# A change to a kernel

A Trainium2 kernel in raw Bass for eight cores. Each change is traced through the code before it is run; then its result is given, and at the end why.

## The inputs

The reference program's inputs, by name, type and shape, before any split over the cores:

~~~text
L0_attn_x: float32 [8, 256, 128]
L0_attn_W_q: float32 [128, 128]
L0_attn_W_k: float32 [128, 128]
L0_attn_W_v: float32 [128, 128]
L0_ffn_Wr1: float32 [128, 64]
L0_ffn_br1: float32 [64]
L0_ffn_ln_scale: float32 [64]
L0_ffn_ln_bias: float32 [64]
L0_ffn_Wr2: float32 [64, 8]
L0_ffn_br2: float32 [8]
L0_ffn_W1: float32 [8, 128, 1024]
L0_ffn_b1: float32 [8, 1024]
L0_ffn_W2: float32 [8, 512, 128]
L0_ffn_b2: float32 [8, 128]
L1_attn_conv1_w: float32 [512, 1, 5]
L1_attn_conv1_b: float32 [512]
L1_attn_conv2_w: float32 [128, 4, 5]
L1_attn_conv2_b: float32 [128]
L1_attn_ln0_g: float32 [128]
L1_attn_ln0_b: float32 [128]
L1_attn_Wq: float32 [4, 128, 128]
L1_attn_bq: float32 [4, 128]
L1_attn_Wk: float32 [4, 128, 128]
L1_attn_bk: float32 [4, 128]
L1_attn_Wv: float32 [4, 128, 128]
L1_attn_bv: float32 [4, 128]
L1_attn_lnA_g: float32 [4, 128]
L1_attn_lnA_b: float32 [4, 128]
L1_attn_W1: float32 [128, 512]
L1_attn_b1: float32 [512]
L1_attn_W2: float32 [512, 128]
L1_attn_b2: float32 [128]
L1_attn_ln2_g: float32 [128]
L1_attn_ln2_b: float32 [128]
L1_ffn_w1_w: float32 [512, 128]
L1_ffn_w1_s: float32 [512]
L1_ffn_w2_w: float32 [512, 128]
L1_ffn_w2_s: float32 [512]
L1_ffn_h1_w: float32 [512, 512]
L1_ffn_h1_s: float32 [512]
L1_ffn_h2_w: float32 [512, 512]
L1_ffn_h2_s: float32 [512]
L1_ffn_w3_w: float32 [128, 512]
L1_ffn_w3_s: float32 [128]
~~~

## The kernel

This version passes the check below. Parts that the changes do not touch are left out, as marked.

~~~python
from contextlib import ExitStack
import numpy as np
import concourse.bass as bass
from concourse import mybir
F32 = mybir.dt.float32
F32R = mybir.dt.float32r
ALU = mybir.AluOpType
ACT = mybir.ActivationFunctionType
AX = mybir.AxisListType
P = 128
CORES, N, D = 8, 256, 128
T = N // P
E, F = 8, 512
FC = F // P
R = D // 2
L = 4
HEADS = 16
HD = D // HEADS
TAPS, PAD = 5, 2
# ... lines 20 to 22 left out
SLOTS = 5
YB = 3
# ... lines 25 to 28 left out
EARLY = 2
LAG = 2
C1_PE, C1_VEC, C1_POOL = (0, 3), 1, 2
GELU_ORDER = (1, 0, 2, 3)
# ... lines 33 to 46 left out
SECOND = Cols(("wq", D), ("x_t", T * D), ("ident", P))
ROUTER = Cols(("wr1", R), ("br1", R), ("r_g", 1), ("r_b", 1), ("wr2", E), ("number", E),
              ("e_b1", 2 * FC * E), ("e_b2", EARLY * D))
EXPERT = Cols(("w1", 2 * F), ("w2", FC * D))
TERN = Cols(("w12", 2 * F), ("h1", FC * F), ("h2", FC * F), ("w3", FC * D))
TERN_CUTS = TERN["w3"].start // TERN_CUT
# ... lines 53 to 59 stand in the diff
class Steps:
    def __init__(self, sem, *steps):
        self.sem, self.first, self.count, self.n = sem, {}, dict(steps), 0
        for name, count in steps:
            assert name not in self.first
            self.first[name] = self.n
            self.n += count
    def after(self, name, k=0):
        return self.first[name] + k + 1
def abreast(names):
    return [(n, t) for n in names for t in range(T)]
def in_turn(names):
# ... lines 72 to 79 stand in the diff
    return [("sumF", T), ("k0", 1), ("nF0", 1), ("k1", 1), ("nF1", 1)] if i < L else [("lastF", T)]
def build(nc, a, out):
    ctx = ExitStack()
    with ctx:
        def sb(name, shape, dt=F32):
            return ctx.enter_context(nc.sbuf_tensor(name, shape, dt))
        def sem(name):
            return ctx.enter_context(nc.semaphore(name))
        bank = [ctx.enter_context(nc.psum_tensor(f"bank{i}", [P, 512], F32)) for i in range(8)]
        first = sb("first", [P, FIRST.n])
        second = sb("second", [P, SECOND.n])
# ... lines 91 to 94 left out
        late = sb("late", [P, LATE.n])
        att_w = sb("att_w", [P, ATT.n])
        rows = sb("rows", [1, ROWS.n])
        ident = second[:, SECOND["ident"]]
        x_t = second[:, SECOND["x_t"]].rearrange("p (t d) -> p t d", t=T)
        def col(name, k=0):
            at = LATE[name].start + k
            return late[:, at:at + 1]
        def tokens(v):
            return v.rearrange("p (t d) -> p t d", t=T)
        def tile(t):
            return slice(t * P, (t + 1) * P)
        mean_of = sb("mean_of", [P, P])
        minus_half = sb("minus_half", [P, 2 * T])
        ones = sb("ones", [P, P])
# ... lines 110 to 116 stand in the diff
        hF = sb("hF", [P, N])
        q_t = sb("q_t", [P, T, D])
        k_sb = hF[:].rearrange("p (t d) -> p t d", t=T)
        ssq = sb("ssq", [P, 2, T])
        rn = sb("rn", [P, 2, T])
        kv_t = sb("kv_t", [P, T, D])
        sum_t = sb("sum_t", [P, T, D])
# ... lines 124 to 135 left out
        both = sb("both", [P, T, E])
# ... lines 137 to 148 left out
        diag1 = sb("diag1", [P, len(C1_PE) * TAPS, P])
# ... lines 150 to 154 left out
        tap2 = [tap[:, TAPS + n if TAPS + n < 2 * FC else n, :] for n in range(len(POOL2) * 2)]
# ... lines 156 to 159 left out
        gain_w, shift_w = (in_slots(SLOTS - 2, 2 * L, 2 * D)[:, n * L:(n + 1) * L, :] for n in range(2))
        q_w = in_slots(SLOTS - 2, 3 * L, 2 * D)[:, 2 * L:, :]
        kv_w = in_slots(0, L, 4 * D)
        kv_p = in_slots(2, T, 2 * D)
        sumF = in_slots(2, 3 * T, D)[:, 2 * T:, :]
        xhat = sb("xhat", [P, T, D])
        f_bias = sb("f_bias", [P, D])
        nF = sb("nF", [P, N])
        q_bias = sb("q_bias", [P, 2 * L])
        kg = sb("kg", [P, T, D])
        kc = sb("kc", [P, T, D])
        ks = sb("ks", [P, T, D])
        qg = sb("qg", [P, N])
# ... lines 173 to 175 left out
        kmh = sb("kmh", [P, HEADS])
        kr0 = sb("kr0", [P, D])
        kvm = sb("kvm", [P, D])
        z = sb("z", [P, T * HEADS])
# ... lines 180 to 189 left out
        w2_got = [sem(f"w2_got{e}") for e in range(2)]
        tern_got, late_got, att_got, rows_got = sem("tern_got"), sem("late_got"), sem("att_got"), sem("rows_got")
        out_put = sem("out_put")
# ... lines 193 to 199 stand in the diff
        mix_act = Steps(sem("mix_act"), ("k2", T), ("k", T), ("q2", T), ("q", T), ("x1hi", 1), ("x1F", 1))
        mix_vec = Steps(sem("mix_vec"), ("clipk", T), ("kv0", 1), ("clipq", 1), ("kv1", 1),
                        *norm_steps(before=("gated", "sum")), ("x1lo", 1))
        mix_pool = Steps(sem("mix_pool"), ("rk", T), ("rq", 1), ("rstd", 1))
        w1_hi, w1_lo, first_lo, one_row = sem("w1_hi"), sem("w1_lo"), sem("first_lo"), sem("one_row")
        blank_set, b2_got, y_set = sem("blank_set"), sem("b2_got"), sem("y_set")
        route_pe = Steps(sem("route_pe"), ("h", 1), ("hT", 1), ("logit", 1), ("blank", 1))
        route_act = Steps(sem("route_act"), ("gelu", 1), ("lead", 1))
        route_vec = Steps(sem("route_vec"), ("hidden", 1), ("stats", T), ("aggr", T), ("norm", T), ("best", T), ("which", T),
                          ("less", 1), ("whichf", 1), ("first", T), ("apart", T), ("both", T), ("twice", T), ("weight", 1))
        route_pool = Steps(sem("route_pool"), ("rstd", 1))
# ... lines 211 to 213 left out
        x2_vec = Steps(sem("x2_vec"), *norm_steps())
        x2_pool = Steps(sem("x2_pool"), ("rstd", 1), ("x2b", 1))
        tern_hi, tern_lo = sem("tern_hi"), sem("tern_lo")
        pool2 = [at for j in GELU_ORDER for at in POOL2.get(j, ())]
        conv_pe = Steps(sem("conv_pe"), ("T", T), ("T_vec", 1), ("tap1", len(C1_PE)), ("sum", T), *handed_pe(0))
        conv_act = Steps(sem("conv_act"), ("x2F", T), ("tap", TAPS),
# ... lines 220 to 235 stand in the diff
            "istats0 iaggr0 igain0 istats1 iaggr1 iapply0 ostats0 igain1 oaggr0 "
            "iapply1 ostats1 oaggr1 oapply0 oapply1").split()]
        ffn_vec = Steps(sem("ffn_vec"), *[(f"{n}{t}", 1) for n, t in ffn_order])
        ffn_pool = Steps(sem("ffn_pool"), ("irstd", T), ("orstd", T))
        ter_pe = Steps(sem("ter_pe"), ("gu", FC), ("h1", FC), ("h2", FC), ("y", T))
        behind = [(n, c) for c in range(FC + 1) for n, c in ((0, c), (1, c - 1)) if 0 <= c < FC]
        ter_act = Steps(sem("ter_act"), ("x3hi", T), *[(("silu", "hAhi")[n] + str(c), 1) for n, c in behind], ("h1", FC), ("h2", FC))
        ter_vec = Steps(sem("ter_vec"), ("x3lo", T), *[(("h", "hAlo")[n] + str(c), 1) for n, c in behind],
                        *[(f"{n}{c}", 1) for c in range(FC) for n in ("hBhi", "hBlo")], ("x3", T), *norm_steps(order=in_turn))
        ter_pool = Steps(sem("ter_pool"), ("rstd", T))
        block = ctx.enter_context(nc.Block())
        def norm_parts(dve, steps, src, eps, ready=None, tag=""):
            def stats(t):
                if ready:
                    ready(t)
                nc.vector.bn_stats(st[eps][:, t, 0:6], src[t]).then_inc(steps.sem, 1)
            def aggr(t):
                dve.wait_ge(steps.sem, steps.after(f"{tag}stats{t}"))
                dve.wait_ge(set_pool.sem, set_pool.after("eps3"))
                nc.vector.bn_aggr(mv[:, :, t], st[eps][:, t, :]).then_inc(steps.sem, 1)
            return {tag + "stats": stats, tag + "aggr": aggr}
# ... lines 257 to 268 stand in the diff
            n = T // steps.count[tag + "rstd"]
# ... lines 270 to 278 stand in the diff
        def hi_products(dst, whi, wlo, xhi, start):
            nc.tensor.matmul(dst, whi, xhi, start=start, stop=False)
            nc.tensor.matmul(dst, wlo, xhi, start=False, stop=False)
        def lo_product(dst, whi, xlo, stop):
            return nc.tensor.matmul(dst, whi, xlo, start=False, stop=stop)
        def stay_warm(dst, n, width=P):
            for _ in range(n):
                nc.tensor.matmul(dst[:, 0:width], mean_of[:], mean_of[:, 0:width], start=True, stop=True)
# ... lines 287 to 292 left out
        turn_bank = [bank[4], bank[3]]
        sum_turned = [bank[4][:, 0:P], bank[3][:, N:N + P]]
        kv_w_bank, q_bias_bank = [bank[5]] + [bank[6]] * (L - 1), bank[2]
        conv_bank, c2_bank, vec_bank, x2_vec_bank = [bank[5], bank[0]], bank[6:8], bank[1], bank[7][:, 0:N + 2 * PAD]
        kv_bank, q_bank, small_bank, kvm_bank = bank[0:2], [bank[2], bank[7]], bank[5], bank[6]
        o_bank, h_bank = q_bank, turn_bank
        kmean, den = small_bank[:, 0:1], small_bank[:, 32:32 + T * HEADS]
# ... lines 300 to 310 left out
        def _(sp):
            sp.dma_start(first[:], a["first"]).then_inc(first_got, 16)
            sp.dma_start(second[:], a["second"]).then_inc(second_got, 16)
# ... lines 314 to 334 left out
        def _(pe):
# ... lines 336 to 339 left out
            pe.wait_ge(set_pool.sem, set_pool.after("mean_of"))
# ... lines 341 to 350 left out
            for t in range(T):
                pe.wait_ge(mix_vec.sem, mix_vec.after(f"kv{t}"))
                mm = nc.tensor.matmul(mean_bank[:, 0:D], mean_of[:], kv_t[:, t, :], start=(t == 0), stop=(t == T - 1))
# ... lines 354 to 356 left out
            def down(s):
# ... lines 358 to 364 left out
                for t in range(T):
                    mm = nc.tensor.matmul(y_bank[e][t], p[:, e % 2, j, tile(t)], expert[:, e % SLOTS, at:at + D],
# ... lines 367 to 369 left out
            def route_h():
                pe.wait_ge(router_got, 16)
                pe.wait_ge(mix_act.sem, mix_act.after("x1F"))
                for t in range(T):
                    mm = nc.tensor.matmul(route_bank[:, t * R:(t + 1) * R], x1F[:, tile(t)], router[:, ROUTER["wr1"]],
                                          start=(t == 0), stop=(t == T - 1))
                mm.then_inc(route_pe.sem, 1)
            def route_turn():
                for t in range(T):
                    pe.wait_ge(route_vec.sem, route_vec.after("norm", t))
                    mm = nc.tensor.transpose(route_bank[0:R, N + t * P:N + (t + 1) * P], hn[:, t, :], ident)
                mm.then_inc(route_pe.sem, 1)
            def route_logits():
                pe.wait_ge(route_act.sem, route_act.after("gelu"))
                pe.wait_ge(one_row, 1)
                for t in range(T):
                    mm = nc.tensor.matmul(route_bank[:, t * E:(t + 1) * E], hT[:, tile(t)], router[0:R + 1, ROUTER["wr2"]],
# ... lines 387 to 440 left out
                pe.wait_ge(set_pool.sem, set_pool.after("centred"))
# ... lines 442 to 464 left out
            q_shifted(range(L // 2))
            pe.wait_ge(kv_kept, 1)
            turn(pe, conv_pe, x2_t, turn_bank, x2_vec)
            for t in range(T):
                mm = nc.tensor.transpose(x2_vec_bank[:, PAD + t * P:PAD + (t + 1) * P], x2_t[:, t, :], ident)
            mm.then_inc(conv_pe.sem, 1)
            q_shifted(range(L // 2, L))
# ... lines 472 to 474 left out
            pe.wait_ge(diags, len(C1_PE) * TAPS + len(PE2))
            pe.wait_ge(set_pool.sem, set_pool.after("x2pad"))
            for n in range(len(C1_PE)):
                for k in range(TAPS):
                    mm = nc.tensor.matmul(conv_bank[n][:, 0:N], diag1[:, n * TAPS + k, :], x2F[:, k:k + N],
                                          start=(k == 0), stop=(k == TAPS - 1))
                mm.then_inc(conv_pe.sem, 1)
            pe.wait_ge(conv_vec.sem, conv_vec.after("tap1", TAPS - 1))
# ... lines 483 to 487 left out
            pe.wait_ge(conv_pool.sem, conv_pool.after("tap2", len(pool2) - 2))
            for t in range(T):
                nc.tensor.matmul(c2_bank[t][:, 0:D], c2P[:, tile(t)], ident, start=False, stop=False)
            pe.wait_ge(conv_vec.sem, conv_vec.after("both"))
            for t in range(T):
                nc.tensor.matmul(c2_bank[t][:, 0:D], c2F[:, 1, tile(t)], ident, start=False, stop=True).then_inc(conv_pe.sem, 1)
# ... lines 494 to 500 stand in the diff
                was_act = att_act[i - 1] if i else conv_act
                pe.wait_ge(q_scaled, i + 1)
                for t in range(T):
                    pe.wait_ge(was_act.sem, was_act.after(f"k{t}"))
                    mm = nc.tensor.matmul(kmean, kg[:, t, :], mean_of[:, 0:1], start=(t == 0), stop=(t == T - 1))
                    if t == T - 1:
                        mm.then_inc(m.sem, 1)
                    pe.wait_ge(was_act.sem, was_act.after(f"nF{t}"))
# ... lines 509 to 514 stand in the diff
                pe.wait_ge(vec.sem, vec.after("v1"))
                pe.wait_ge(vec.sem, vec.after("turned1", 0))
# ... lines 517 to 526 stand in the diff
                mm.then_inc(m.sem, 1)
                pe.wait_ge(vec.sem, vec.after("kvm"))
                for t in range(T):
                    pe.wait_ge(vec.sem, vec.after(f"q{t}", 1))
                    nc.tensor.matmul(o_bank[t][:, 0:D], qc[:, tile(t)], kvm[:], start=True, stop=False)
                    nc.tensor.matmul(o_bank[t][:, 0:D], qs[:, tile(t)], kvm[:], start=False, stop=True).then_inc(m.sem, 1)
                    pe.wait_ge(act.sem, act.after("hF"))
                    nc.tensor.transpose(h_bank[t][:, tile(t)], hF[:, tile(t)], ident).then_inc(m.sem, 1)
                if i + 2 < L:
                    kv_weights(i + 2)
                    early_kv(i + 1, m, act, vec, lambda: kv_biases(i + 2))
                elif i + 1 < L:
                    stay_warm(kvm_bank, 2)
                    early_kv(i + 1, m, act, vec, lambda: stay_warm(kvm_bank, 2))
                else:
                    stay_warm(kvm_bank, 6)
                    pe.wait_ge(vec.sem, vec.after("z"))
                    pe.wait_ge(tern_hi, 1)
# ... lines 545 to 551 stand in the diff
                for c in range(FC):
                    n = t * FC + c
                    if n >= len(up1_bank):
                        pe.wait_ge(ffn_act.sem, ffn_act.after("gelu", n - len(up1_bank)))
                    nc.tensor.matmul(up1_bank[n % len(up1_bank)][:, 0:P], fw1[:, c * P:(c + 1) * P], hF[:, tile(t)],
                                     start=True, stop=True).then_inc(ffn_pe.sem, 1)
            for t in range(T):
                pe.wait_ge(down_set, t + 1)
                for c in range(FC):
                    pe.wait_ge(ffn_act.sem, ffn_act.after("gelu", t * FC + c))
                    mm = nc.tensor.matmul(down_bank[t][:, 0:D], ffh[:, c, tile(t)], fw2[:, c, :], start=False, stop=(c == FC - 1),
                                          skip_group_check=True)
                mm.then_inc(ffn_pe.sem, 1)
            stay_warm(up1_bank[0], 12)
            turn(pe, ffn_pe, x3_t, turn_bank, ffn_vec, "oapply", warm=up1_bank[0])
# ... lines 567 to 576 left out
            for name, dst, hi, lo, got, n in (("h1", h1_bank, hAhi, hAlo, (ter_act, "hAhi"), "hAlo"),
                                              ("h2", h2_bank, hBhi, hBlo, (ter_vec, "hBhi"), "hBlo")):
                pe.wait_ge(tern_lo, TERN_READY[name])
                for k in range(FC - LAST_K):
                    pe.wait_ge(got[0].sem, got[0].after(f"{got[1]}{k}"))
                    for c in range(FC):
                        if (name, k, c) == ("h1", 0, FC - 1):
                            pe.wait_ge(ter_vec.sem, ter_vec.after("h1"))
                        hi_products(dst[c][:, 0:N], tw(thi, name, k, c), tw(tlo, name, k, c), hi[:, k, :], k == 0)
                    pe.wait_ge(ter_vec.sem, ter_vec.after(f"{n}{k}"))
                    for c in range(FC):
                        lo_product(dst[c][:, 0:N], tw(thi, name, k, c), lo[:, k, :], False)
                for c in range(FC):
                    for k in range(FC - LAST_K, FC):
# ... lines 591 to 593 left out
                        mm = lo_product(dst[c][:, 0:N], tw(thi, name, k, c), lo[:, k, :], k == FC - 1)
                    mm.then_inc(ter_pe.sem, 1)
            pe.wait_ge(w3_scaled, 1)
            for t in range(T):
                pe.wait_ge(ter_vec.sem, ter_vec.after("x3", t))
                for k in range(FC):
                    pe.wait_ge(ter_act.sem, ter_act.after("h2", k))
                    mm = nc.tensor.matmul(ty_bank[t][:, 0:D], h2[:, k, tile(t)], w3[:, k, :], start=False, stop=(k == FC - 1),
                                          skip_group_check=True)
                mm.then_inc(ter_pe.sem, 1)
        @block.scalar
        def _(act):
            act.wait_ge(set_pool.sem, set_pool.after("warm"))
# ... lines 607 to 625 left out
            act.wait_ge(mix_pe.sem, mix_pe.after("T", T - 1))
# ... lines 627 to 637 left out
            def set_y(e):
                if e < EARLY:
                    act.wait_ge(router_got, 16)
                    src = router[:, ROUTER["e_b2"].start + e * D:ROUTER["e_b2"].start + (e + 1) * D]
                else:
                    act.wait_ge(b2_got, 16)
                    src = e_b2[:, e - EARLY, :]
# ... lines 645 to 650 left out
                if e < E - 1:
                    at = e // YB % 2 * N
                    dst = tokens((bank[0], bank[1], bank[3])[e % YB][:, at:at + N])
# ... lines 654 to 690 left out
            act.wait_ge(set_pool.sem, set_pool.after("warm"))
# ... lines 692 to 716 left out
                act.wait_ge(conv_pe.sem, conv_pe.after("T", t))
# ... lines 718 to 724 left out
            for j in GELU_ORDER:
                if j in C1_PE:
                    act.wait_ge(conv_pe.sem, conv_pe.after("tap1", C1_PE.index(j)))
                elif j == C1_POOL:
                    act.wait_ge(conv_pool.sem, conv_pool.after("tap1", TAPS - 2))
                else:
                    act.wait_ge(conv_vec.sem, conv_vec.after("tap1", TAPS - 1))
                src = conv_bank[C1_PE.index(j)][:, 0:N] if j in C1_PE else c1F[:, j, inner]
# ... lines 733 to 763 left out
                act.wait_ge(ffn_pe.sem, ffn_pe.after("T", t))
# ... lines 765 to 782 left out
        def _(dve):
# ... lines 784 to 830 left out
            def after(name, k=0):
                dve.wait_ge(route_vec.sem, route_vec.after(name, k))
# ... lines 833 to 844 left out
                dve.wait_ge(route_pool.sem, route_pool.after("rstd"))
# ... lines 846 to 886 left out
            def add(e):
# ... lines 888 to 932 left out
            normalise(dve, x2_vec, [acc[:, t, :] for t in range(T)], x2_t, 1e-5, x2_pool, (last_expert,), added)
            m = conv_vec
            dve.wait_ge(conv_pe.sem, conv_pe.after("T_vec"))
            dve.wait_ge(set_pool.sem, set_pool.after("pads"))
            dve.wait_ge(x2_edges, 2)
            for k in range(TAPS):
                c1, w = c1F[:, C1_VEC, PAD:PAD + N], col("c1_w", C1_VEC * TAPS + k)
                if k == 0:
                    nc.vector.tensor_scalar(c1, x2_vec_bank[:, 0:N], w, None, ALU.mult).then_inc(m.sem, 1)
                else:
                    dve.wait_ge(m.sem, m.after("tap1", k - 1))
                    nc.vector.scalar_tensor_tensor(out=c1, in0=x2_vec_bank[:, k:k + N], scalar=w, in1=c1,
                                                   op0=ALU.mult, op1=ALU.add).then_inc(m.sem, 1)
            dve.wait_ge(q_biased, L)
            at = LATE["bq"].start
            nc.vector.tensor_tensor(q_bias[:, 0:L], q_bias_bank[:, 0:L], late[:, at:at + L], ALU.add).then_inc(m.sem, 1)
            for n, (j, k) in enumerate(VEC2):
                so_far, w = vec_bank[:, (n % 2) * N:(n % 2 + 1) * N], col("c2_w", j * TAPS + k)
                c2 = c2F[:, 0, :] if n == len(VEC2) - 2 else so_far
                dve.wait_ge(conv_act.sem, conv_act.after(f"gelu{j}"))
                if n == 0:
                    nc.vector.tensor_scalar(c2, c1F[:, j, k:k + N], w, col("c2_b"), ALU.mult, ALU.add).then_inc(m.sem, 1)
                elif n == 1:
                    nc.vector.tensor_scalar(c2, c1F[:, j, k:k + N], w, None, ALU.mult).then_inc(m.sem, 1)
                else:
                    dve.wait_ge(m.sem, m.after("tap2", n - 2))
                    nc.vector.scalar_tensor_tensor(out=c2, in0=c1F[:, j, k:k + N], scalar=w, in1=so_far,
                                                   op0=ALU.mult, op1=ALU.add).then_inc(m.sem, 1)
            last = (len(VEC2) - 1) % 2 * N
            dve.wait_ge(m.sem, m.after("tap2", len(VEC2) - 1))
            nc.vector.tensor_tensor(c2F[:, 1, :], vec_bank[:, last:last + N], c2F[:, 0, :], ALU.add).then_inc(m.sem, 1)
            def scaled(i, m, t, part):
                at = slice(part * D, (part + 1) * D)
                nc.vector.scalar_tensor_tensor(out=kv_p[:, t, at], in0=kv_bank[t][:, at], scalar=rs[:, t:t + 1],
                                               in1=kv_w[:, i, (2 + part) * D:(3 + part) * D], op0=ALU.mult, op1=ALU.add).then_inc(m.sem, 1)
# ... lines 968 to 973 stand in the diff
                dve.wait_ge(conv_pe.sem, conv_pe.after("sum", t))
                nc.vector.tensor_tensor(sums[t], c2_bank[t][:, 0:D], x2_t[:, t, :], ALU.add).then_inc(conv_vec.sem, 1)
# ... lines 976 to 982 stand in the diff
                was_act = att_act[i - 1] if i else conv_act
                def in_pairs(v):
                    return v.rearrange("p (a b) -> p a b", b=2)
                def turned_k(t):
                    dve.wait_ge(was_act.sem, was_act.after(f"k{t}"))
                    nc.vector.scalar_tensor_tensor(out=kc[:, t, :], in0=kg[:, t, :], scalar=0.21, in1=cos_t[:, t, :],
                                                   op0=ALU.add, op1=ALU.mult).then_inc(m.sem, 1)
                    nc.vector.scalar_tensor_tensor(out=in_pairs(ks[:, t, :]), in0=in_pairs(kg[:, t, :])[:, :, ::-1], scalar=0.21,
                                                   in1=in_pairs(sin_t[:, t, :]), op0=ALU.add, op1=ALU.mult).then_inc(m.sem, 1)
                def turned_q(t, part):
                    dst, src, at, by = ((qc, qg, "q", "cosF"), (qs, qsg, "qsw", "sinF"))[part]
                    dve.wait_ge(act.sem, act.after(f"{at}{t}"))
                    nc.vector.scalar_tensor_tensor(out=dst[:, tile(t)], in0=src[:, tile(t)], scalar=0.21, in1=late[:, LATE[by]][:, tile(t)],
                                                   op0=ALU.add, op1=ALU.mult).then_inc(m.sem, 1)
                turned_k(0)
                for t in range(T):
# ... lines 999 to 1007 stand in the diff
                nc.vector.tensor_tensor(kvm[:], kvm_bank[:, 0:D], late[:, LATE["headmask"]], ALU.mult).then_inc(m.sem, 1)
                turned_q(1, 0)
                turned_q(1, 1)
                dve.wait_ge(pe.sem, pe.after("den"))
                nc.vector.reciprocal(z[:], den).then_inc(m.sem, 1)
                def divided(t):
                    dve.wait_ge(m.sem, m.after("z"))
                    dve.wait_ge(pe.sem, pe.after(f"o{t}"))
                    nc.vector.tensor_tensor(sums[t].rearrange("p (h e) -> p h e", e=HD), o_bank[t][:, 0:D].rearrange("p (h e) -> p h e", e=HD),
                                            z[:, t * HEADS:(t + 1) * HEADS].unsqueeze(2).to_broadcast([P, HEADS, HD]),
                                            ALU.mult).then_inc(m.sem, 1)
                def with_h(t):
                    dve.wait_ge(m.sem, m.after(f"oz{t}"))
# ... lines 1021 to 1027 stand in the diff
                                        ALU.subtract).then_inc(tern_lo, 1)
# ... lines 1029 to 1035 stand in the diff
                nc.vector.tensor_tensor(down_bank[t][:, 0:D], kg[:, t, :], f_bias[:], ALU.add).then_inc(down_set, 1)
            for n in range(TERN_CUTS - 3):
                split_tern(n)
            m = ffn_vec
# ... lines 1040 to 1042 left out
            def with_gain(t):
                dve.wait_ge(m.sem, m.after(f"iaggr{t}"))
                nc.vector.scalar_tensor_tensor(out=xhat[:, t, :], in0=downs[t], scalar=mv[:, 0, t:t + 1], in1=late[:, LATE["ln2_g"]],
                                               op0=ALU.subtract, op1=ALU.mult).then_inc(m.sem, 1)
            def with_shift(t):
# ... lines 1048 to 1051 left out
                nc.vector.scalar_tensor_tensor(out=sums[t], in0=xhat[:, t, :], scalar=rs[:, t:t + 1], in1=x2b_t[:, t, :],
                                               op0=ALU.mult, op1=ALU.add).then_inc(m.sem, 1)
            def shifted(t):
                dve.wait_ge(m.sem, m.after(f"iapply{t}"))
            def outer(t):
                norm_apply(dve, m, sums, x3_t, ffn_pool, t, "o")
# ... lines 1058 to 1062 left out
            for t in range(T):
                dve.wait_ge(ter_act.sem, ter_act.after("x3hi", t))
                nc.vector.tensor_tensor(x3lo[:, tile(t)], turn_bank[t][:, tile(t)], x3hi[:, tile(t)].bitcast(F32),
                                        ALU.subtract).then_inc(m.sem, 1)
            split_tern(TERN_CUTS - 3)
            for n, c in behind:
                if n == 0:
                    dve.wait_ge(ter_act.sem, ter_act.after(f"silu{c}"))
                    nc.vector.scalar_tensor_tensor(out=ffh[:, c, :], in0=tup_bank[c][:, 0:N], scalar=col("w2_s", c), in1=u[:, c % 2, :],
                                                   op0=ALU.mult, op1=ALU.mult).then_inc(m.sem, 1)
                else:
                    dve.wait_ge(ter_act.sem, ter_act.after(f"hAhi{c}"))
                    nc.vector.tensor_tensor(hAlo[:, c, :], ffh[:, c, :], hAhi[:, c, :].bitcast(F32), ALU.subtract).then_inc(m.sem, 1)
# ... lines 1076 to 1078 left out
            nc.vector.tensor_tensor(w3, w3, late[:, LATE["w3_s"]].unsqueeze(1).to_broadcast([P, FC, D]), ALU.mult).then_inc(w3_scaled, 1)
            for c in range(FC):
# ... lines 1081 to 1083 left out
                nc.vector.tensor_tensor(hBlo[:, c, :], h2[:, c, :], hBhi[:, c, :].bitcast(F32), ALU.subtract).then_inc(m.sem, 1)
# ... lines 1085 to 1089 left out
            normalise(dve, m, [ty_bank[t][:, 0:D] for t in range(T)], o_t, 1e-5, ter_pool, (), last_sum, order=in_turn)
        @block.gpsimd
        def _(pool):
            nc.gpsimd.memset(mean_of[:], 1.0 / N).then_inc(set_pool.sem, 1)
            nc.gpsimd.memset(minus_half[:], -0.5).then_inc(set_pool.sem, 1)
            for stats, m2 in ((st[1e-5], 1e-5 * D), (st[1e-12], 1e-12 * D), (rstat[0], 1e-6 * R)):
                nc.gpsimd.memset(stats[:, :, 6:8], 0.0).then_inc(set_pool.sem, 1)
                nc.gpsimd.memset(stats[:, :, 8:9], m2).then_inc(set_pool.sem, 1)
            nc.gpsimd.memset(ones[:], 1.0).then_inc(set_pool.sem, 1)
            nc.gpsimd.memset(c1F[:], 0.0).then_inc(set_pool.sem, 1)
# ... lines 1100 to 1105 stand in the diff
                nc.gpsimd.tensor_tensor(rn[:, 0, t:t + 1], ssq[:, 0, t:t + 1], minus_half[:, 0:1], ALU.pow).then_inc(mix_pool.sem, 1)
            pool.wait_ge(mix_vec.sem, mix_vec.after("clipq"))
            nc.gpsimd.tensor_tensor(rn[:, 1, :], ssq[:, 1, :], minus_half[:, 0:T], ALU.pow).then_inc(mix_pool.sem, 1)
            def split_w1(e, part):
                pool.wait_ge(w1_hi, 2 * e + part + 1)
                half = slice(F, 2 * F) if part == 0 else slice(0, F)
                nc.gpsimd.tensor_tensor(w1lo[:, e % W1SETS, half], expert[:, e % SLOTS, EXPERT["w1"]][:, half],
                                        w1hi[:, e % W1SETS, half].bitcast(F32), ALU.subtract).then_inc(w1_lo, 1)
            norm_power(pool, mix_pool, mix_vec)
            pool.wait_ge(mix_vec.sem, mix_vec.after(f"apply{T - 1}"))
            for e in range(1, E):
                if e == 2:
                    pool.wait_ge(route_vec.sem, route_vec.after("aggr", T - 1))
                    nc.gpsimd.tensor_tensor(rstat[2][:], rstat[1][:, 1, :], minus_half[:, 0:T], ALU.pow).then_inc(route_pool.sem, 1)
                if e == 6:
                    pool.wait_ge(second_got, 16)
                    nc.gpsimd.tensor_scalar(centred[:], ident, 1.0 / D, None, ALU.subtract).then_inc(set_pool.sem, 1)
                if e == E - 1:
                    pool.wait_ge(late_got, 16)
                    nc.gpsimd.tensor_tensor(f_bias[:], late[:, LATE["f_shift"]], late[:, LATE["f_b2"]], ALU.add).then_inc(f_biased, 1)
# ... lines 1126 to 1129 left out
            for k in range(1, TAPS):
                pool.wait_ge(conv_act.sem, conv_act.after("tap", k))
                if k >= 2:
                    pool.wait_ge(conv_pool.sem, conv_pool.after("tap1", k - 2))
                nc.gpsimd.tensor_tensor(c1, tap[:, 0, :] if k == 1 else c1, tap[:, k, :], ALU.add).then_inc(conv_pool.sem, 1)
            for n in range(1, len(pool2)):
                pool.wait_ge(conv_act.sem, conv_act.after(f"tap{pool2[n]}"))
                if n >= 2:
# ... lines 1138 to 1143 stand in the diff
                m = att_pool[i]
# ... lines 1145 to 1150 stand in the diff
def constants():
    f = np.float32
    inv = f(1.0) / f(10000.0) ** (np.arange(0, D, 2, dtype=f) / f(D))
    freqs = np.repeat(np.arange(N, dtype=f)[:, None] * inv[None, :], 2, axis=-1)
    cos, sin = np.cos(freqs), np.sin(freqs) * np.where(np.arange(D) % 2 == 0, f(-1), f(1))
    head = np.arange(D) // HD
    of = (head[:, None] == np.arange(HEADS)[None, :]).astype(f)
    return {
# ... lines 1159 to 1165 stand in the diff
    return x.reshape(-1, P, x.shape[-1]).transpose(1, 0, 2).reshape(P, -1)
def packed(cols, parts):
    m = np.concatenate([np.asarray(parts[n], np.float32).reshape(P, -1) for n in cols.at], axis=1)
    assert m.shape == (P, cols.n)
    return np.ascontiguousarray(m)
def kernel(**inputs):
# ... lines 1172 to 1182 left out
    shared = {
# ... lines 1184 to 1194 left out
        "late": packed(LATE, {
            "c1_w": v["L1_attn_conv1_w"].reshape(D, J * TAPS), "c2_w": v["L1_attn_conv2_w"].reshape(D, J * TAPS),
# ... lines 1197 to 1203 left out
            "f_gain": row(v["L1_attn_lnA_g"][L - 1]), "f_shift": row(v["L1_attn_lnA_b"][L - 1]), "f_b2": row(v["L1_attn_b2"]), **c}),
        "att_w": packed(ATT, {
            **{f"{i}kv": np.concatenate([v["L1_attn_Wk"][i], v["L1_attn_Wv"][i]], axis=1) for i in range(L)},
# ... lines 1207 to 1214 left out
             "second": packed(SECOND, {"wq": wq, "x_t": by_tile(x[b]), "ident": c["ident"]}), **shared} for b in range(CORES)]
# ... lines 1216 to 1221 left out
~~~

## The check

Each version is built for the chip and then run in the instruction-level simulator with its race detector on. The run must end, and the outputs must be finite and agree with the reference within bounds. A version can fail by a data race, a semaphore race, a deadlock, NaN or inf, wrong values, a read of memory that it has not written, or a refusal by the build. The simulator fills memory that was never written with NaN and refuses most reads of bytes that still belong to an earlier tile.

## Change 1, to the kernel above

~~~diff
--- before.py
+++ after.py
@@ -53,7 +53,7 @@
 TERN_READY = {n: TERN[n].stop // TERN_CUT for n in ("w12", "h1", "h2")}
 LATE = Cols(("c1_w", J * TAPS), ("c2_w", J * TAPS), ("c1_b", J), ("c2_b", 1), ("f_b1", FC), ("w1_s", FC), ("w2_s", FC),
             ("h1_s", FC), ("h2_s", FC), ("gain", L + 1), ("shift", L + 1), ("bq", L), ("swap", P), ("head", HEADS),
-            ("head21", HEADS), ("head21_eps", HEADS), ("headmask", D), ("cos_t", T * D), ("sin_t", T * D), ("cosF", N), ("sinF", N),
+            ("head21", HEADS), ("headmask", D), ("cos_t", T * D), ("sin_t", T * D), ("cosF", N), ("sinF", N),
             ("ln2_g", D), ("ln2_b", D), ("w3_s", D), ("f_gain", D), ("f_shift", D), ("f_b2", D))
 ATT = Cols(*[(f"{i}{w}", n) for i in range(L) for w, n in (("kv", 2 * D), ("q", D), ("qsw", D))], ("f_w1", F), ("f_w2", F))
 ROWS = Cols(("kv", L * 2 * D))
@@ -72,8 +72,9 @@
     return [(n, t) for t in range(T) for n in names]
 def staggered(names):
     return sorted(((n, t) for n in names for t in range(T)), key=lambda x: names.index(x[0]) + 1.5 * x[1])
-def norm_steps(before=(), ends=("apply",), order=abreast):
-    return [(f"{n}{t}", 1) for n, t in order((*before, "stats", "aggr"))] + [(f"{n}{t}", 1) for t in range(T) for n in ends]
+def norm_steps(before=(), ends=("apply",), order=abreast, own=T):
+    return [(f"{n}{t}", 1) for n, t in order((*before, "stats", "aggr"))] + [(f"{n}{t}", 1) for t in range(T) for n in ends
+                                                                            if n != "apply" or t < own]
 def handed_pe(i):
     return [*([("sumT", T), ("kv", T)] if i < L else []), ("hT", T)]
 def handed_act(i):
@@ -110,7 +111,7 @@
         centred = sb("centred", [P, P])
         warm = sb("warm", [P, 4])
         c21 = sb("c21", [P, P])
-        kmh_eps = sb("kmh_eps", [P, HEADS])
+        eps_z = sb("eps_z", [P, 1])
         st = {eps: sb(f"st{n}", [P, T, 9]) for n, eps in enumerate((1e-5, 1e-12))}
         mv = sb("mv", [P, 2, T])
         rs = sb("rs", [P, T])
@@ -193,7 +194,7 @@
         w3_scaled, f_biased, down_set = sem("w3_scaled"), sem("f_biased"), sem("down_set")
         down_blank, f_gain = sem("down_blank"), sem("f_gain")
         set_pool = Steps(sem("set_pool"), *[(name, 1) for name in ("mean_of", "half", "eps0", "eps1", "eps2", "eps3", "eps4", "eps5", "ones", "pads", "x2pad", "warm",
-                                                                   "c21", "centred")])
+                                                                   "c21", "eps_z", "centred")])
         q_scaled, q_biased = sem("q_scaled"), sem("q_biased")
         kv_scaled, kv_biased, kv_made, kv_kept = sem("kv_scaled"), sem("kv_biased"), sem("kv_made"), sem("kv_kept")
         mix_pe = Steps(sem("mix_pe"), ("k", T), ("q", T), ("v", T), ("mean", 1), ("T", T))
@@ -220,16 +221,16 @@
                          *[x for j in GELU_ORDER for x in ((f"gelu{j}", 1), *((f"tap{at}", 1) for at in POOL2.get(j, ())))],
                          ("q_bias_sw", 1), *handed_act(0))
         conv_vec = Steps(sem("conv_vec"), ("tap1", TAPS), ("q_bias", 1), ("tap2", len(VEC2)), ("both", 1),
-                         *norm_steps(before=("sum",), ends=("apply", "k"), order=staggered))
-        conv_pool = Steps(sem("conv_pool"), ("tap1", TAPS - 1), ("tap2", len(pool2) - 1), ("rstd", T))
+                         *norm_steps(before=("sum",), ends=("apply", "k"), order=staggered, own=1))
+        conv_pool = Steps(sem("conv_pool"), ("tap1", TAPS - 1), ("tap2", len(pool2) - 1), ("rstd", T), ("xhat1", 1))
         att_pe = [Steps(sem(f"att_pe{i}"), ("q0", 1), ("kmean", 1), ("q1", 1), ("kvm", 1), ("den", 1), ("o0", 1), ("h_t0", 1), ("o1", 1),
                         ("h_t1", 1), *handed_pe(i + 1)) for i in range(L)]
         att_act = [Steps(sem(f"att_act{i}"), ("q0", 1), ("qsw0", 1), ("q1", 1), ("qsw1", 1), ("hF", 1),
                          *handed_act(i + 1)) for i in range(L)]
-        att_vec = [Steps(sem(f"att_vec{i}"), ("turned0", 2), ("v0", 1), ("v1", 1), ("turned1", 2), ("kmh", 1), ("kmh_eps", 1),
-                         ("q0", 2), ("kvm", 1), ("q1", 2), ("z", 1), *norm_steps(before=("oz", "sum"), order=staggered,
+        att_vec = [Steps(sem(f"att_vec{i}"), ("turned0", 2), ("v0", 1), ("v1", 1), ("turned1", 2), ("kmh", 1),
+                         ("q0", 2), ("kvm", 1), ("q1", 2), ("z", 1), *norm_steps(before=("oz", "sum"), order=staggered, own=1,
                                                            ends=("apply", "k") if i + 1 < L else ("apply",))) for i in range(L)]
-        att_pool = [Steps(sem(f"att_pool{i}"), ("kr0", 1), ("rstd", T)) for i in range(L)]
+        att_pool = [Steps(sem(f"att_pool{i}"), ("kr0", 1), ("rstd", T), ("xhat1", 1)) for i in range(L)]
         ffn_pe = Steps(sem("ffn_pe"), ("up", T * FC), ("down", T), ("T", T))
         ffn_act = Steps(sem("ffn_act"), ("gelu", T * FC))
         ffn_order = [(n[:-1], int(n[-1])) for n in (
@@ -257,12 +258,13 @@
         def norm_apply(dve, steps, src, dst, power, t, tag=""):
             dve.wait_ge(power.sem, power.after(tag + "rstd", min(t, power.count[tag + "rstd"] - 1)))
             nc.vector.tensor_scalar(dst[:, t, :], src[t], mv[:, 0, t:t + 1], rs[:, t:t + 1], ALU.subtract, ALU.mult).then_inc(steps.sem, 1)
-        def normalise(dve, steps, src, dst, eps, power, before=(), ready=None, then=None, order=abreast):
+        def normalise(dve, steps, src, dst, eps, power, before=(), ready=None, then=None, order=abreast, own=T):
             parts = (*before, *norm_parts(dve, steps, src, eps, ready).values())
             for part, t in order(parts):
                 part(t)
             for t in range(T):
-                norm_apply(dve, steps, src, dst, power, t)
+                if t < own:
+                    norm_apply(dve, steps, src, dst, power, t)
                 if then:
                     then(t)
         def norm_power(pool, steps, vec, tag=""):
@@ -270,9 +272,15 @@
             for t in range(0, T, n):
                 pool.wait_ge(vec.sem, vec.after(f"{tag}aggr{t + n - 1}"))
                 nc.gpsimd.tensor_tensor(rs[:, t:t + n], mv[:, 1, t:t + n], minus_half[:, 0:n], ALU.pow).then_inc(steps.sem, 1)
-        def turn(pe, steps, src, dst, vec, name="apply", warm=None):
-            for t in range(T):
-                pe.wait_ge(vec.sem, vec.after(f"{name}{t}"))
+        def second_xhat(pool, steps):
+            pool.wait_ge(steps.sem, steps.after("rstd", T - 1))
+            nc.gpsimd.tensor_scalar(xhat[:, 1, :], sum_t[:, 1, :], mv[:, 0, 1:2], rs[:, 1:2], ALU.subtract, ALU.mult).then_inc(steps.sem, 1)
+        def turn(pe, steps, src, dst, vec, name="apply", warm=None, second=None):
+            for t in range(T):
+                if t == 1 and second:
+                    pe.wait_ge(second.sem, second.after("xhat1"))
+                else:
+                    pe.wait_ge(vec.sem, vec.after(f"{name}{t}"))
                 nc.tensor.transpose(dst[t][:, tile(t)], src[:, t, :], ident).then_inc(steps.sem, 1)
                 if warm is not None and t < T - 1:
                     stay_warm(warm, 1)
@@ -494,7 +502,7 @@
             nc.tensor.matmul(q_bias_bank[:, L:2 * L], late[:, LATE["swap"]], q_bias[:, 0:L], start=True, stop=True).then_inc(q_biased, 1)
             pe.wait_ge(conv_act.sem, conv_act.after(f"gelu{GELU_ORDER[-1]}"))
             early_kv(0, conv_pe, conv_act, conv_vec)
-            turn(pe, conv_pe, xhat, turn_bank, conv_vec, warm=conv_bank[0])
+            turn(pe, conv_pe, xhat, turn_bank, conv_vec, warm=conv_bank[0], second=conv_pool)
             pe.wait_ge(att_got, 16)
             for i in range(L):
                 m, act, vec, pool = att_pe[i], att_act[i], att_vec[i], att_pool[i]
@@ -509,6 +517,8 @@
                     for n in range(2):
                         mm = nc.tensor.matmul(q_bank[t][:, tile(n)], q_w[:, i, tile(n)], nF[:, tile(t)], start=True, stop=True)
                     mm.then_inc(m.sem, 1)
+                pe.wait_ge(set_pool.sem, set_pool.after("eps_z"))
+                nc.tensor.matmul(den, c21[:], eps_z[:].to_broadcast([P, T * HEADS]), start=True, stop=False)
                 pe.wait_ge(pool.sem, pool.after("kr0"))
                 pe.wait_ge(vec.sem, vec.after("v0"))
                 nc.tensor.matmul(kvm_bank[:, 0:D], kr0[:], kv_p[:, 0, D:2 * D], start=True, stop=False)
@@ -517,10 +527,9 @@
                 nc.tensor.matmul(kvm_bank[:, 0:D], kc[:, 1, :], kv_p[:, 1, D:2 * D], start=False, stop=False)
                 pe.wait_ge(vec.sem, vec.after("turned1", 1))
                 nc.tensor.matmul(kvm_bank[:, 0:D], ks[:, 1, :], kv_p[:, 1, D:2 * D], start=False, stop=True).then_inc(m.sem, 1)
-                pe.wait_ge(set_pool.sem, set_pool.after("c21"))
-                pe.wait_ge(vec.sem, vec.after("kmh_eps"))
-                nc.tensor.matmul(den.rearrange("p (t h) -> p t h", t=T), c21[:], kmh_eps[:].unsqueeze(1).to_broadcast([P, T, HEADS]),
-                                 start=True, stop=False)
+                pe.wait_ge(vec.sem, vec.after("kmh"))
+                nc.tensor.matmul(den.rearrange("p (t h) -> p t h", t=T), c21[:], kmh[:].unsqueeze(1).to_broadcast([P, T, HEADS]),
+                                 start=False, stop=False)
                 for t in range(T):
                     pe.wait_ge(act.sem, act.after(f"q{t}"))
                     mm = nc.tensor.matmul(den[:, t * HEADS:(t + 1) * HEADS], qg[:, tile(t)], kmh[:], start=False, stop=(t == T - 1))
@@ -545,7 +554,7 @@
                     for t in range(T):
                         mm = nc.tensor.matmul(down_bank[t][:, 0:D], blank[:, 0:P], blank[:, 0:D], start=True, stop=True)
                     mm.then_inc(down_blank, 1)
-                turn(pe, m, xhat, turn_bank, vec, warm=q_bank[0])
+                turn(pe, m, xhat, turn_bank, vec, warm=q_bank[0], second=pool)
             was_act = att_act[L - 1]
             for t in range(T):
                 pe.wait_ge(was_act.sem, was_act.after("lastF", t))
@@ -968,6 +977,8 @@
             def k_scaled_by(i, m, pe):
                 def k(t):
                     dve.wait_ge(pe.sem, pe.after("kv", t))
+                    power = att_pool[i - 1] if i else conv_pool
+                    dve.wait_ge(power.sem, power.after("rstd", t))
                     scaled(i, m, t, 0)
                 return k if i < L else None
             def conv_sum(t):
@@ -976,7 +987,7 @@
             def conv_summed(t):
                 dve.wait_ge(conv_vec.sem, conv_vec.after(f"sum{t}"))
             normalise(dve, m, sums, xhat, 1e-12, conv_pool, (conv_sum,), conv_summed, then=k_scaled_by(0, m, conv_pe),
-                      order=staggered)
+                      order=staggered, own=1)
             cos_t, sin_t = (tokens(late[:, LATE[n]]) for n in ("cos_t", "sin_t"))
             for i in range(L):
                 m, pe, act = att_vec[i], att_pe[i], att_act[i]
@@ -999,9 +1010,8 @@
                     scaled(i, m, t, 1)
                 turned_k(1)
                 dve.wait_ge(pe.sem, pe.after("kmean"))
-                for dst, plus in ((kmh, "head21"), (kmh_eps, "head21_eps")):
-                    nc.vector.scalar_tensor_tensor(out=dst[:], in0=late[:, LATE["head"]], scalar=kmean, in1=late[:, LATE[plus]],
-                                                   op0=ALU.mult, op1=ALU.add).then_inc(m.sem, 1)
+                nc.vector.scalar_tensor_tensor(out=kmh[:], in0=late[:, LATE["head"]], scalar=kmean, in1=late[:, LATE["head21"]],
+                                               op0=ALU.mult, op1=ALU.add).then_inc(m.sem, 1)
                 turned_q(0, 0)
                 turned_q(0, 1)
                 dve.wait_ge(pe.sem, pe.after("kvm"))
@@ -1021,7 +1031,7 @@
                     dve.wait_ge(pe.sem, pe.after(f"h_t{t}"))
                     nc.vector.tensor_tensor(sums[t], sums[t], h_bank[t][:, tile(t)], ALU.add).then_inc(m.sem, 1)
                 normalise(dve, m, sums, xhat, 1e-12, att_pool[i], (divided, with_h), summed, then=k_scaled_by(i + 1, m, pe),
-                          order=staggered)
+                          order=staggered, own=1)
             def split_tern(n):
                 dve.wait_ge(tern_hi, n + 1)
                 nc.vector.tensor_tensor(tlo[:, tern_cut(n)], tern[:, tern_cut(n)], thi[:, tern_cut(n)].bitcast(F32),
@@ -1029,7 +1039,10 @@
             dve.wait_ge(down_blank, 1)
             dve.wait_ge(f_biased, 1)
             for t in range(T):
-                dve.wait_ge(att_vec[L - 1].sem, att_vec[L - 1].after(f"apply{t}"))
+                if t == 0:
+                    dve.wait_ge(att_vec[L - 1].sem, att_vec[L - 1].after("apply0"))
+                else:
+                    dve.wait_ge(att_pool[L - 1].sem, att_pool[L - 1].after("xhat1"))
                 nc.vector.tensor_tensor(kg[:, t, :], xhat[:, t, :], late[:, LATE["f_gain"]], ALU.mult).then_inc(f_gain, 1)
             for t in range(T):
                 dve.wait_ge(f_gain, t + 1)
@@ -1100,6 +1113,7 @@
             nc.gpsimd.memset(x2F[:], 0.0).then_inc(set_pool.sem, 1)
             nc.gpsimd.memset(warm[:], 0.0).then_inc(set_pool.sem, 1)
             nc.gpsimd.memset(c21[:], 0.21).then_inc(set_pool.sem, 1)
+            nc.gpsimd.memset(eps_z[:], 1e-6 / (0.21 * P)).then_inc(set_pool.sem, 1)
             pool.wait_ge(set_pool.sem, set_pool.after("half"))
             for t in range(T):
                 pool.wait_ge(mix_vec.sem, mix_vec.after("clipk", t))
@@ -1138,6 +1152,7 @@
                     pool.wait_ge(conv_pool.sem, conv_pool.after("tap2", n - 2))
                 nc.gpsimd.tensor_tensor(c2P[:], tap2[0] if n == 1 else c2P[:], tap2[n], ALU.add).then_inc(conv_pool.sem, 1)
             norm_power(pool, conv_pool, conv_vec)
+            second_xhat(pool, conv_pool)
             nc.gpsimd.tensor_tensor(x2b_t[:], x2_t[:], late[:, LATE["ln2_b"]].unsqueeze(1).to_broadcast([P, T, D]),
                                     ALU.add).then_inc(x2_pool.sem, 1)
             for i in range(L):
@@ -1145,6 +1160,7 @@
                 pool.wait_ge(att_vec[i].sem, att_vec[i].after("turned0", 1))
                 nc.gpsimd.tensor_tensor(kr0[:], kc[:, 0, :], ks[:, 0, :], ALU.add).then_inc(m.sem, 1)
                 norm_power(pool, m, att_vec[i])
+                second_xhat(pool, m)
             norm_power(pool, ffn_pool, ffn_vec, "i")
             norm_power(pool, ffn_pool, ffn_vec, "o")
             norm_power(pool, ter_pool, ter_vec)
@@ -1159,7 +1175,7 @@
         "ident": np.eye(P, dtype=f),
         "number": np.broadcast_to(np.arange(E, dtype=f).reshape(1, E), (P, E)),
         "cos_t": by_tile(cos), "sin_t": by_tile(sin), "cosF": cos.T, "sinF": sin.T,
-        "head": of, "head21": of * f(0.21), "head21_eps": of * f(0.21 + 1e-6 / (0.21 * HD)),
+        "head": of, "head21": of * f(0.21),
         "headmask": np.where(head[:, None] == head[None, :], f(1.0 / N), f(0)),
     }
 def by_tile(x):
~~~

### Trace

1. Hunks in order.
- `LATE` loses `head21_eps`, and `constants()` loses it too.
- `norm_steps` gains `own`, which drops `apply{t}` for t >= own.
- `kmh_eps` [P,16] goes and `eps_z` [P,1] arrives.
- `set_pool` gains `eps_z` between `c21` and `centred`.
- `conv_vec` and `att_vec` use `own=1`. `att_vec` drops `kmh_eps`. `conv_pool` and `att_pool` gain `xhat1`.
- `normalise` skips `norm_apply` for t >= own. `second_xhat` is added on gpsimd. `turn` takes `second`.
- PE: a new `matmul(den, c21, eps_z, start=True)` in `bank[5]` comes before the kvm group. The kmh product now has `start=False` and waits on `kmh`.
- DVE: `k` waits on the rstd step, only `kmh` is made, and `f_gain` waits on `xhat1` for t=1.
- Pool: a memset of `eps_z`, and calls of `second_xhat` after each `norm_power`.

2. Do the step counts match the increments? The tail of `norm_steps` with `ends=("apply","k")`, own=1 and T=2 gives apply0, k0, k1. `normalise` issues apply0, then(0)=k0, then(1)=k1. For i=3 `ends=("apply",)` gives apply0 alone, and `k_scaled_by(4,...)` returns None. In `att_vec`, turned0(2), v0, v1, turned1(2), kmh, q0(2), kvm, q1(2), z matches the code, with one increment for kmh. The counts agree. A use of `apply1` in lines left out cannot be seen.

3. Pool steps. In `att_pool`, kr0=1, rstd=2 and 3, xhat1=4. `second_xhat` waits for `after("rstd",1)` = 3 and then increments to 4. `norm_power` has n = T // 2 = 1, so rs[:,1] is written after `aggr1`. In `conv_pool`, tap1, tap2, rstd and xhat1 come in program order as well.

4. Are the inputs of `second_xhat` ready? It reads `sum_t[:,1,:]`, `mv[:,0,1:2]` and `rs[:,1:2]`, all in SBUF, with fp32 [P,1] scalars. The definition of `sums` is left out; if it names `sum_t`, then sum1 precedes stats1 by the wait in `summed`, stats1 precedes aggr1 by the wait in `aggr`, and Pool waited for aggr1 through `norm_power`. rs[:,1] comes from Pool itself, behind a semaphore wait. The reads are ordered.

5. Can those bytes be overwritten too early? In layer i+1, `divided(1)` writes sum_t[:,1] after `o1`. `o1` needs q1, q1 needs nF1, nF1 is made from the turned xhat, and that transpose waits for `xhat1`. So Pool's reads of sum_t and mv are finished. The next write of xhat[:,1] needs aggr1 of the next layer, which hangs on the same chain, so PE's old transpose has ended. The same holds for `rs`. DVE's k1 reads rs[:,1] after `power.after("rstd", 1)`, which replaces the wait that apply1 used to carry.

6. Last layer. `f_gain` for t=1 reads xhat[:,1] after `att_pool[3].after("xhat1")`, and t=0 reads it after apply0. Both readers have a wait on the writer. `turn` waits on the same step.

7. Is there a deadlock between DVE k1, Pool and PE? k1 needs pe kv1 and rstd1. rstd1 needs aggr1, issued earlier on DVE. PE's kv1 stands in `early_kv`, before `turn`, and `turn` waits only for apply0 and xhat1. There is no cycle in the printed lines.

8. `eps_z`. Pool writes 1e-6/(0.21*128), and PE waits for `after("eps_z")` = 14. The sum over 128 partitions is 0.21*128*1e-6/(0.21*128) = 1e-6. The old form was 0.21*8*1e-6/(0.21*8) = 1e-6 for each head. The value is kept. Reaching 14 covers `c21` at 13, an earlier increment on the same Pool queue. `centred` becomes 15, the last. `eps_z[:].to_broadcast([P, 32])` is [128,32] in SBUF, legal as a moving operand.

9. Accumulation in `den`. den is `bank[5]` columns 32 to 63, and kmean is column 0 of the same bank. The eps matmul with start=True clears the written-bits of the whole bank but leaves the data; the kmean group has already closed with `stop=(t == T-1)`, so its value survives. Between the eps matmul and the last den matmul only kvm products in `bank[6]` are printed beside the group's own den products, and the kvm products do not touch bank 5. The sum then adds correctly.

10. Who reads bank 5 while the eps matmul writes it? The removed lines were `pe.wait_ge(vec.sem, vec.after("kmh_eps"))` followed by the den matmul. That wait put every den write behind DVE's reads of `scalar=kmean`. The new wait on `kmh` stands after the eps matmul, so it no longer covers it. For layer 0 the PE order is:
- kmean t=0.
- q0, sem 1.
- kmean t=1, sem 2.
- the wait for nF1, then the two q1 matmuls, sem 3.
- the wait for set_pool >= 14, long since met.
- the eps matmul into bank 5, all 128 partitions, without an increment.

11. DVE for the same layer issues turned_k(0), scaled v0 and v1, and turned_k(1), then `dve.wait_ge(pe.sem, pe.after("kmean"))`, that is pe.sem >= 2, then `scalar_tensor_tensor(... scalar=kmean ...)`, which reads bank 5 column 0. Does any wait place this read after the eps matmul? The threshold 2 is met before q1 is issued. The waits in turned_k are on ACT's k0 and k1, which precede the q1 products and say nothing of a later matmul. So DVE may read before, during or after.

12. Does any wait place the eps matmul after the read? PE's waits before it are q_scaled, k0, nF0, k1, nF1 and eps_z, and none of them depends on `kmh` of this layer. The `v0` and `turned1` waits come later, and even those precede kmh on DVE. Neither direction is ordered, in any of the four layers.

13. Do disjoint columns excuse it? The Trainium skill's page "PSUM — Partial Sum Buffer" says that a TensorE write and a VectorE read in one bank and quadrant at once collide, disjoint columns included, and asks for guarding by bank. Both accesses span all four quadrants of bank 5. A usual schedule may keep them apart, since DVE has six operations ahead of kmh while PE needs only q1, but no semaphore enforces it.

14. The other DVE read of bank 5 in a layer, `reciprocal(z, den)`, waits for `den`. The next layer's kmean and eps matmuls follow through k0, and so through o, sum and apply. That pair is ordered.

15. Weighing. The Pool xhat path, the step counts and the den arithmetic hold in the printed lines. The fault left is the eps matmul writing `bank[5]` with nothing to order it against DVE's read of `kmean` there. A detector that compares PSUM by bank should report it in layer 0. If it compared only bytes, columns 0 and 32 to 63 would not meet and the version would pass with right values. The forecast is a PSUM bank conflict.

Verdict before the run: it fails with a data race (chance of passing: 27 in 100).

### Result

The version failed with a data race.

~~~text
PsumBankConflict: PSUM bank conflict (core 0): DVE READ(bank5) and the earlier PE WRITE(bank5) both use PSUM bank 5, partitions 0-31, and nothing orders them: the earlier instruction is PE instruction #349 and engine DVE is only synchronized with PE instructions through #346.
Prior Instruction I-618 :  PE Matmult wait:S[set_pool]>=14 out=[dt.float32@bank5_set+32:[[512, 128], [1, 32]]] in=[dt.float32@eps_z_set:[[1, 128], [0, 32]], dt.float32@c21_set:[[128, 128], [1, 128]]] start_tensor_calc=True stop_tensor_calc=False tile_size=(128, 128) tile_position=(0, 0) 
Current Instruction I-1810 : DVE TensorScalarPtr wait:S[att_pe0]>=2 out=[dt.float32@kmh_set:[[16, 128], [1, 16]]] in=[dt.float32@late_set+207:[[2159, 128], [1, 16]], dt.float32@bank5_set:[[512, 128], [1, 1]], dt.float32@late_set+223:[[2159, 128], [1, 16]]] op0=AluOpType.mult reverse0=False op1=AluOpType.add reverse1=False apply_transpose=False is_tensor_scalar_addr=False is_scalar_tensor_tensor=True is_tensor_tensor_scan=False negate_second_output=False  update:S[att_vec0]++1
~~~

## Trying a fix

Steps 10 to 12 found it: DVE's `kmean` read, released by `att_pe0` >= 2, is ordered only through PE #346, while the eps matmul is #349 in bank 5. It must follow `kmh`; moving it behind that existing wait adds no earlier stall.

~~~diff
--- before.py
+++ after.py
@@ -518,6 +518,4 @@
                         mm = nc.tensor.matmul(q_bank[t][:, tile(n)], q_w[:, i, tile(n)], nF[:, tile(t)], start=True, stop=True)
                     mm.then_inc(m.sem, 1)
-                pe.wait_ge(set_pool.sem, set_pool.after("eps_z"))
-                nc.tensor.matmul(den, c21[:], eps_z[:].to_broadcast([P, T * HEADS]), start=True, stop=False)
                 pe.wait_ge(pool.sem, pool.after("kr0"))
                 pe.wait_ge(vec.sem, vec.after("v0"))
@@ -528,5 +526,7 @@
                 pe.wait_ge(vec.sem, vec.after("turned1", 1))
                 nc.tensor.matmul(kvm_bank[:, 0:D], ks[:, 1, :], kv_p[:, 1, D:2 * D], start=False, stop=True).then_inc(m.sem, 1)
+                pe.wait_ge(set_pool.sem, set_pool.after("eps_z"))
                 pe.wait_ge(vec.sem, vec.after("kmh"))
+                nc.tensor.matmul(den, c21[:], eps_z[:].to_broadcast([P, T * HEADS]), start=True, stop=False)
                 nc.tensor.matmul(den.rearrange("p (t h) -> p t h", t=T), c21[:], kmh[:].unsqueeze(1).to_broadcast([P, T, HEADS]),
                                  start=False, stop=False)
~~~

The `kmh` count rises when DVE has finished reading `kmean`, so the first write of `den` now follows that read in all four layers, as the removed `kmh_eps` wait arranged. DVE needs only `kmean`, `k` and `kv` before `kmh`, never `kvm`, so no cycle appears. Counts and the accumulated products are unchanged. The remaining risk is a later fault on the new `xhat1` path, in left-out lines that leaned on `apply1`; the printed chains look ordered. Chance of passing: 88 in 100.

The patched version passed the check.

The run confirms that waiting for `kmh` before the eps product orders it behind DVE's `kmean` read and that no second fault shows; it was not run on a chip. The patch cures the fault. It gives up issuing the eps product ahead of the kvm group, while `eps_z`, the single `kmh` step and the `xhat1` path stay. The moved `eps_z` wait was not tested alone. The try's "It must follow `kmh`" is too strict, since either order of the two accesses would do. In the printed lines DVE could instead wait for this layer's `kvm` count before it reads `kmean`. That count comes after the eps product in PE order and does not need `kmh`, and the eps product leaves the data of column 0 in place. That version was not run.

## Why change 1 failed

The deciding rule, that two engines may not use one bank and quadrant at once even at disjoint columns, comes from the Trainium skill's PSUM page. Before the change, the first den product waited for `kmh_eps`, the later of DVE's two reads of `kmean`. A chip does not hold either engine back: an overlap can give wrong reads and status 1004. How often it would occur is not run.

The trace in hindsight. The forecast was right. Steps 10 to 13 decided it, and they hold. One remark in step 1 is false: `second_xhat` is not called after each `norm_power`, only after those of `conv_pool` and `att_pool`; the calls for `mix_pool`, `ffn_pool` and `ter_pool` have none. Nothing in the verdict rests on it. Step 4 rests on the left-out definition of `sums`, which it says, and in the attention layers also on that of `summed`, which it does not say; only `conv_summed` is printed. Step 14 rests partly on left-out ACT and `early_kv` lines, and step 5 on the left-out ACT lines that make nF1; neither says so. The result settles step 15's doubt: the detector compares banks, since columns 0 and 32 to 63 do not meet. The Pool `xhat1` path stays in the patched version, which passed.

To carry over. When a PSUM product is moved ahead of a wait, list every other engine's read or write of that bank in the same quadrants, at any column, and find the wait that still orders each against it, in either direction.
